# A change to a kernel

A Trainium2 kernel in raw Bass. Each change is traced through the code before it is run; then its result is given, and at the end why.

## The inputs

The reference program's inputs, by name, type and shape:

~~~text
x: float32 [4, 64, 256]
ctx_1024: float32 [4, 1024, 256]
L0_xattn_Wq: float32 [256, 1024]
L0_xattn_Wk: float32 [256, 1024]
L0_xattn_Wv: float32 [256, 1024]
L0_xattn_Wo: float32 [1024, 256]
L0_xattn_bo: float32 [256]
L0_attn_Wq: float32 [256, 256]
L0_attn_Wk: float32 [256, 256]
L0_attn_Wv: float32 [256, 256]
L0_attn_rel_bias_table: float32 [1023, 16]
L0_attn_ln_gamma: float32 [256]
L0_attn_ln_beta: float32 [256]
L0_ffn_Wq: float32 [16, 256, 16]
L0_ffn_Wk: float32 [16, 256, 16]
L0_ffn_Wv: float32 [16, 256, 16]
L0_ffn_gate_W: float32 [256, 8]
L0_ffn_W1: float32 [8, 256, 1024]
L0_ffn_b1: float32 [8, 1024]
L0_ffn_W2: float32 [8, 1024, 256]
L0_ffn_b2: float32 [8, 256]
L0_ffn_ln1_g: float32 [256]
L0_ffn_ln1_b: float32 [256]
L0_ffn_ln2_g: float32 [256]
L0_ffn_ln2_b: float32 [256]
~~~

## The kernel

This version passes the check below. Parts that the changes do not touch are left out, as marked.

~~~python
from contextlib import ExitStack
import concourse.bass as bass
from concourse import mybir
P = 128
ALU = mybir.AluOpType
ACT = mybir.ActivationFunctionType
F32 = mybir.dt.float32
F32R = mybir.dt.float32r
BF16 = mybir.dt.bfloat16
U32 = mybir.dt.uint32
AX_X = mybir.AxisListType.X
EPS = 1e-5
def perceiver_block(nc, a, out):
    NB, NQ, D = a["x"].shape
    NC_ = a["ctx"].shape[1]
    NT = NB * NQ // P
    KD = D // P
    NH = 16
    INNER = a["xattn_Wq"].shape[1]
    DH = INNER // NH
    NPAIR = NH // 2
    HD = D // NH
    HC = P // HD
    JT = NC_ // P
    ROWS = 512
    TG = ROWS // P
    GB = NH * NQ // ROWS
    NG = GB * NB
    NE, _, FF = a["W1"].shape
    FT = FF // P
    TOK = NB * NQ
    XSCALE = float(DH) ** -0.5
    SSCALE = float(D) ** -0.5
    HEADS_G = ROWS // NQ
    assert (NT, KD, NPAIR, JT, TG, GB, FT, TOK) == (2, 2, 8, 8, 4, 2, 8, 256)
    ctx = ExitStack()
    with ctx:
        def sem(name):
            return ctx.enter_context(nc.semaphore(name))
        def sb(stack, name, shape, dt=F32):
            return stack.enter_context(nc.sbuf_tensor(name, shape, dt))
        S = ctx.enter_context(nc.psum_tensor("S", [P, 4, 512], F32))
        T = ctx.enter_context(nc.psum_tensor("T", [P, 2, 512], F32))
        U = ctx.enter_context(nc.psum_tensor("U", [P, 2, 512], F32))
# ... lines 45 to 47 left out
        causal = sb(ctx, "causal", [P, NQ])
        causal_bf = sb(ctx, "causal_bf", [P, NQ], BF16)
        iota8 = sb(ctx, "iota8", [P, NE])
        pw = sb(ctx, "pw", [P, 16])
        xr = sb(ctx, "xr", [P, NT, D])
        xb = sb(ctx, "xb", [P, NT, D])
        xn = sb(ctx, "xn", [P, NT, D])
        xnT = sb(ctx, "xnT", [P, KD, TOK])
        vec = sb(ctx, "vec", [P, 7, D])
        stats = sb(ctx, "stats", [P, NT, 6])
        mv = sb(ctx, "mv", [P, NT, 2])
        rstd = sb(ctx, "rstd", [P, NT])
        self_w = sb(ctx, "self_w", [P, 2, 3, KD, D])
        gate = sb(ctx, "gate", [P, KD, NE])
# ... lines 62 to 64 left out
        small = sb(ctx, "small", [P, NT, 8, 8])
        mx8i = sb(ctx, "mx8i", [P, NT, 8], U32)
        cw = sb(ctx, "cw", [P, NT, NE])
# ... lines 68 to 87 left out
        UT = sb(rb, "UT", [P, KD, NH, TOK])
        Wv = Wq
        OT = Qblk[:, :, :, :, :].rearrange("p b h c q -> p (b h c q)")[:, 0:NPAIR * TOK].rearrange(
# ... lines 91 to 101 left out
        acc = sb(rc, "acc", [P, NT, D])
        y = sb(rc, "y", [P, NT, D])
        xin = sb(rc, "xin", [P, NT, D])
        fin = sb(rc, "fin", [P, NT, D])
        rd = ExitStack()
        qT = sb(rd, "qT", [P, KD, TOK])
        kblk = sb(rd, "kblk", [P, KD, NB, HC, NQ])
        Vblk = sb(rd, "Vblk", [P, NB, NPAIR, 2 * HD])
        E = sb(rd, "E", [P, NT, NH, NQ])
        PT = sb(rd, "PT", [P, NT, NPAIR, P])
        nm = sb(rd, "nm", [P, NT, NH])
        rs = sb(rd, "rs", [P, NT, NH])
        ri = sb(rd, "ri", [P, NT, NH])
        rd.close()
        re_ = ExitStack()
# ... lines 117 to 163 left out
        mv_ok = sem("mv_ok")
        var_ok = sem("var_ok")
        rstd_ok = sem("rstd_ok")
        xn_ok = sem("xn_ok")
# ... lines 168 to 171 left out
        power_ok = sem("power_ok")
# ... lines 173 to 177 left out
        vzero = sem("vzero")
# ... lines 179 to 185 left out
        pt_v = sem("pt_v")
        ao_mm = sem("ao_mm")
        bv_mm = sem("bv_mm")
        y_ok = sem("y_ok")
        xin_ok = sem("xin_ok")
        cbf_ok = sem("cbf_ok")
        yT_mm = sem("yT_mm")
# ... lines 193 to 208 left out
        acc_ok = sem("acc_ok")
        res_ok = sem("res_ok")
        fin_ok = sem("fin_ok")
        def f(t):
            return t.bitcast(F32)
        def bc(t, dim, n):
            t = t.unsqueeze(dim)
            return t.broadcast_to([*t.shape[:dim], n, *t.shape[dim + 1:]])
# ... lines 217 to 224 left out
        def _(sp):
            sp.dma_start(xr[:, :, :], x_v).then_inc(in_x, 16)
            for dst, name in ((ident, "ident"), (headmask, "headmask"), (causal, "causal"), (iota8, "iota8")):
                sp.dma_start(dst[:, :], a[name]).then_inc(in_const, 16)
            sp.dma_start(Wq[:, :, :], a["xattn_Wq"].rearrange("(k p) n -> p k n", p=P)).then_inc(in_Wq, 16)
            sp.dma_start(WkT[:, :, :], a["xattn_WkT"].rearrange("(r p) d -> p r d", p=P)).then_inc(in_WkT, 16)
            sp.dma_start(ctxT_raw[:, :, :], ctxT_v[0]).then_inc(in_ctxT, 16)
            sp.dma_start(ctx_raw[:, :, :], ctx_v[0][:, 0:JT // 2, :]).then_inc(in_ctx, 16)
            for i, name in enumerate(("bo", "gamma", "beta", "g1", "b1n", "g2", "b2n")):
                sp.dma_start(vec[:, i, :], a[name].partition_broadcast(P)).then_inc(in_vec, 16)
            sp.wait_ge(q_mm, 4)
            sp.dma_start(Wv[:, :, :], a["xattn_Wv"].rearrange("(k p) n -> p k n", p=P)).then_inc(in_Wv, 16)
            for s in range(2):
                for i, name in enumerate(("q", "k", "v")):
                    sp.dma_start(self_w[:, s, i, :, :],
                                 a[f"self{s}_{name}"].rearrange("(k p) n -> p k n", p=P)).then_inc(in_later, 16)
            sp.dma_start(gate[:, :, :], a["gate"].rearrange("(k p) n -> p k n", p=P)).then_inc(in_later, 16)
            sp.dma_start(b1T[:, :, :], a["b1"].rearrange("p (e f) -> p e f", e=NE)).then_inc(in_later, 16)
            sp.dma_start(b2[:, :], a["b2"]).then_inc(in_later, 16)
            for i in range(2):
                sp.dma_start(biasT[:, :, i, :], a["biasT"]).then_inc(in_later, 16)
            sp.wait_ge(ctx_lo_ok, JT // 2)
            sp.dma_start(ctx_raw[:, :, :], ctx_v[0][:, JT // 2:JT, :]).then_inc(in_ctx, 16)
            with sp.Fori(0, NB - 1) as b:
                sp.wait_ge(ctxT_lo_ok, b * 4 + 4)
                sp.dma_start(ctxT_raw[:, :, :], ctxT_v[bass.ds(b + 1, 1)].rearrange("o p k n -> p (o k) n")
                             ).then_inc(in_ctxT, 16)
                for half in range(2):
                    sp.wait_ge(ctx_lo_ok, b * JT + JT + half * (JT // 2))
                    sp.dma_start(ctx_raw[:, :, :],
                                 ctx_v[bass.ds(b + 1, 1), :, half * (JT // 2):(half + 1) * (JT // 2), :].rearrange(
                                     "o p j d -> p (o j) d")).then_inc(in_ctx, 16)
            sp.wait_ge(ctxT_lo_ok, 4 * NB)
            sp.dma_start(Wo, a["xattn_Wo"].rearrange("(r p) d -> p r d", p=P)).then_inc(in_Wo, 16)
            sp.wait_ge(wo_mm, NT)
            for e in range(2):
                sp.dma_start(Wraw[:, e, 0, :].rearrange("p (k n) -> p k n", k=KD), W1_v[e]).then_inc(in_W1[e], 16)
                sp.dma_start(Wraw[:, e, 1, :].rearrange("p (k n) -> p k n", k=FT), W2_v[e]).then_inc(in_W2[e], 16)
            with sp.Fori(0, NE // 2 - 1) as turn:
                e = turn * 2
                for i in range(2):
                    sp.wait_ge(w_lo_ok, (e + i) * 8 + 4)
                    sp.dma_start(Wraw[:, i, 0, :].rearrange("p (k n) -> p k n", k=KD),
                                 W1_v[bass.ds(e + (i + 2), 1)].rearrange("o p k n -> p (o k) n")
                                 ).then_inc(in_W1[i], 16)
                    sp.wait_ge(w_lo_ok, (e + i) * 8 + 8)
                    sp.dma_start(Wraw[:, i, 1, :].rearrange("p (k n) -> p k n", k=FT),
                                 W2_v[bass.ds(e + (i + 2), 1)].rearrange("o p k n -> p (o k) n")
                                 ).then_inc(in_W2[i], 16)
            for t in range(NT):
                sp.wait_ge(fin_ok, t + 1)
                sp.dma_start(out_v[:, t, :], fin[:, t, :]).then_inc(stored, 16)
            sp.wait_ge(stored, 16 * NT)
        @block.tensor
        def _(pe):
            mm = nc.tensor.matmul
            def passes3(dst, l_hi, l_lo, r_hi, r_lo, start, stop):
                mm(dst, l_hi, r_hi, start=start, stop=False)
                mm(dst, l_hi, r_lo, start=False, stop=False)
                return mm(dst, l_lo, r_hi, start=False, stop=stop)
            def transpose_rows(stage, src):
                for t in range(NT):
                    pe.wait_ge(xn_ok, NT * stage + t + 1)
                    for k in range(KD):
                        last = nc.tensor.transpose(T[:, t, k * P:(k + 1) * P], src[:, t, k * P:(k + 1) * P],
                                                   ident[:, :])
                    last.then_inc(xnT_mm, 1)
            def absorbed_query(g, b, par):
                for k in range(KD):
                    for r in range(TG):
                        pair = TG * g + r
                        last = mm(S[:, 2 * par + k, r * P:(r + 1) * P], WkT[:, pair, k * P:(k + 1) * P],
                                  Qblk[:, b, pair, :, :] if isinstance(b, int) else
                                  Qblk[:, bass.ds(b, 1), pair, :, :].rearrange("p o c q -> p (o c) q"),
                                  start=True, stop=True)
                last.then_inc(qp_mm, 1)
            def scores(gp, r, par, half):
                for k in range(KD):
                    last = passes3(S[:, 2 * par + half, :], qp_hi[:, gp, k, r * P:(r + 1) * P],
                                   qp_lo[:, gp, k, r * P:(r + 1) * P],
                                   ctxT_hi[:, k, half * 512:(half + 1) * 512],
                                   ctxT_lo[:, k, half * 512:(half + 1) * 512], k == 0, k == KD - 1)
                if half == 1:
                    last.then_inc(sim_ok, 1)
            def transpose_probs(gp, j):
                for r in range(TG):
                    last = nc.tensor.transpose(T[:, j % 2, r * P:(r + 1) * P], probs[:, gp, r, j * P:(j + 1) * P],
                                               ident[:, :])
                last.then_inc(tr_ok, 1)
            def attend(G, b, j):
                pe.wait_ge(pT_lo_ok, G * JT + (j + 1))
                pe.wait_ge(ctx_lo_ok, b * JT + (j + 1))
                if j == 0:
                    pe.wait_ge(ut_a, G + 1)
                    pe.wait_ge(ut_v, G + 1)
                for k in range(KD):
                    last = passes3(U[:, k, :], ctx_hi[:, j, k * P:(k + 1) * P], ctx_lo[:, j, k * P:(k + 1) * P],
                                   pT_hi[:, j % 4, :], pT_lo[:, j % 4, :], j == 0, j == JT - 1)
                last.then_inc(av_ok, 1)
            def group(b, g, ahead):
                G = b * GB + g
# ... lines 326 to 397 left out
            def self_attention(s):
                if s == 0:
                    pe.wait_ge(in_later, 176)
                transpose_rows(s + 1, xn if s == 0 else xin)
                pe.wait_ge(xnT_ok, NT * (s + 2))
                for c in range(KD):
                    for k in range(KD):
                        mm(S[:, 0, c * TOK:(c + 1) * TOK], self_w[:, s, 0, k, c * P:(c + 1) * P], xnT[:, k, :],
                           start=(k == 0), stop=(k == KD - 1))
                for c, dst in ((0, S[:, 1, 0:TOK]), (1, U[:, 0, 0:TOK])):
                    for k in range(KD):
                        last = mm(dst, self_w[:, s, 1, k, c * P:(c + 1) * P], xnT[:, k, :],
                                  start=(k == 0), stop=(k == KD - 1))
                last.then_inc(qk_mm, 1)
                for b in range(NB):
                    for k in range(KD):
                        for c in range(2):
                            last = mm(S[c * NQ:(c + 1) * NQ, 2 + b // 2, (b % 2) * D:(b % 2 + 1) * D],
                                      xnT[:, k, b * NQ:(b + 1) * NQ], self_w[:, s, 2, k, :],
                                      start=(k == 0), stop=(k == KD - 1), skip_group_check=True)
                last.then_inc(v_mm, 1)
                pe.wait_ge(sq_ok, s + 1)
                pe.wait_ge(kb_a, s + 1)
                pe.wait_ge(kb_v, s + 1)
                for t, dst in ((0, T), (1, U)):
                    for c in range(KD):
                        if s == 1:
                            if t == 0 and c == 0:
                                pe.wait_ge(cbf_ok, 1)
                            mm(dst[:, c, :], ident_bf[:, :], bc(causal_bf[:, :], 1, HC), start=True, stop=False,
                               skip_group_check=True)
                        for i in range(2):
                            b = 2 * t + i
                            last = mm(dst[i * NQ:(i + 1) * NQ, c, :], qT[:, c, b * NQ:(b + 1) * NQ],
                                      kblk[:, c, b, :, :], start=(s == 0), stop=True, skip_group_check=True)
                    last.then_inc(sc_mm, 1)
                pe.wait_ge(vb_a, s + 1)
                pe.wait_ge(vb_v, s + 1)
                if s == 0:
                    pe.wait_ge(shift_ok, 1)
                    for pair in range(NPAIR):
                        last = mm(T[:, pair // 4, (pair % 4) * P:(pair % 4 + 1) * P], biasT[:, pair, :, :],
                                  Vblk[:, :, pair, :], start=True, stop=True)
                    last.then_inc(bv_mm, 1)
                for t in range(NT):
                    pe.wait_ge(sexp_ok, NT * s + t + 1)
                    for pair in range(NPAIR):
                        last = nc.tensor.transpose(S[:, 2 * t + pair // 4, (pair % 4) * P:(pair % 4 + 1) * P],
                                                   E[:, t, 2 * pair:2 * pair + 2, :], ident[:, :])
                    last.then_inc(str_mm, 1)
                for t in range(NT):
                    pe.wait_ge(pt_a, NT * s + t + 1)
                    pe.wait_ge(pt_v, NT * s + t + 1)
                    for i in range(2):
                        for pair in range(NPAIR):
                            last = mm(U[i * NQ:(i + 1) * NQ, t, pair * 2 * HD:(pair + 1) * 2 * HD],
                                      PT[:, t, pair, i * NQ:(i + 1) * NQ], Vblk[:, 2 * t + i, pair, :],
                                      start=True, stop=True, skip_group_check=True)
                    last.then_inc(ao_mm, 1)
            self_attention(0)
            self_attention(1)
            for t in range(NT):
                pe.wait_ge(y_ok, t + 1)
                for k in range(KD):
                    last = nc.tensor.transpose(T[:, t, k * P:(k + 1) * P], y[:, t, k * P:(k + 1) * P], ident[:, :])
                last.then_inc(yT_mm, 1)
            def hidden(e, i, f2):
                if f2 == 0:
                    pe.wait_ge(w_lo_ok, e * 8 + 4)
                if not isinstance(e, int) or e > 0:
                    pe.wait_ge(relu_ok, (e - 1) * 4 + (f2 + 1))
                for ft in (2 * f2, 2 * f2 + 1):
                    for k in range(KD):
                        w = slice(k * FF + ft * P, k * FF + (ft + 1) * P)
                        last = passes3(S[:, f2, (ft % 2) * TOK:(ft % 2 + 1) * TOK], Whi[:, i, 0, w], Wlo[:, i, 0, w],
                                       yT_hi[:, k, :], yT_lo[:, k, :], k == 0, k == KD - 1)
                last.then_inc(h_mm, 1)
            def expert_out(e, i, f2):
                dst = (T, U)[i]
                pe.wait_ge(h_lo_ok, e * 4 + (f2 + 1))
                if f2 == 0:
                    pe.wait_ge(w_lo_ok, e * 8 + 8)
                    pe.wait_ge(acc_ok, e * NT + NT)
                for t in range(NT):
                    for ft in (2 * f2, 2 * f2 + 1):
                        w = slice(ft * D, (ft + 1) * D)
                        l_hi = hT_hi[:, i, ft, t * P:(t + 1) * P]
                        l_lo = hT_lo[:, i, ft, t * P:(t + 1) * P]
                        last = passes3(dst[:, t, 0:D], l_hi, l_lo, Whi[:, i, 1, w], Wlo[:, i, 1, w],
                                       ft == 0, ft == FT - 1)
                last.then_inc(eo_mm, 1)
# ... lines 489 to 499 left out
            with pe.Fori(0, NE // 2 - 1) as turn:
                e = turn * 2
                for f2 in range(4):
                    hidden(e + 1, 1, f2)
                    expert_out(e, 0, f2)
                for f2 in range(4):
                    hidden(e + 2, 0, f2)
                    expert_out(e + 1, 1, f2)
            for f2 in range(4):
                hidden(NE - 1, 1, f2)
                expert_out(NE - 2, 0, f2)
            pe.wait_ge(acc_ok, 2 * NT)
            pe.wait_ge(relu_ok, NE * 4)
            for t in range(NT):
                last = nc.tensor.transpose(S[0:NE, 0, t * P:(t + 1) * P], cw[:, t, :], ident[:, :])
# ... lines 515 to 523 left out
        def _(act):
            def copy(dst, src, scale=1.0):
                return nc.scalar.activation(dst, src, ACT.Copy, scale=scale)
            def rows_T(stage):
                for t in range(NT):
                    act.wait_ge(xnT_mm, NT * stage + t + 1)
                    copy(xnT[:, :, t * P:(t + 1) * P],
                         T[:, t, 0:D].rearrange("p (k q) -> p k q", k=KD)).then_inc(xnT_ok, 1)
# ... lines 532 to 534 left out
            def queries(n):
                act.wait_ge(q_mm, n + 1)
                copy(Qblk[0:DH, :, 2 * n:2 * n + 2, 0, :].rearrange("p b r q -> p r b q"),
                     S[0:DH, n, :].rearrange("p (r b q) -> p r b q", r=2, b=NB)).then_inc(q_a, 1)
            for n in range(3):
                queries(n)
            def split_query(G, gp, par):
                act.wait_ge(qp_mm, G + 1)
                copy(qp_hi[:, gp, :, :], S[:, 2 * par:2 * par + 2, :], XSCALE).then_inc(qp_hi_ok, 1)
            def split_ctxT(b):
                act.wait_ge(in_ctxT, b * 16 + 16)
                if not isinstance(b, int) or b > 0:
                    act.wait_ge(sim_ok, b * (GB * TG))
                for n in range(4):
                    k, c = n % 2, n // 2
                    copy(ctxT_hi[:, k, c * 512:(c + 1) * 512],
                         ctxT_raw[:, k, c * 512:(c + 1) * 512]).then_inc(ctxT_hi_ok, 1)
            def exponentials(G, gp, r, par):
                act.wait_ge(max_ok, G * TG + (r + 1))
                nc.scalar.activation(probs[:, gp, r, :], S[:, 2 * par:2 * par + 2, :].rearrange("p a n -> p (a n)"),
                                     ACT.Exp, bias=negmax[:, gp, r:r + 1],
                                     accum_out=rowsum[:, gp, r:r + 1]).then_inc(exp_ok, 1)
            def split_probs(G, j):
                act.wait_ge(tr_ok, G * JT + (j + 1))
                copy(pT_hi[:, j % 4, :], T[:, j % 2, :]).then_inc(pT_hi_ok, 1)
            def group(b, g, ahead):
                G = b * GB + g
# ... lines 562 to 595 left out
            for n in (0, 2):
                act.wait_ge(o_mm, n + 1)
                copy(OT[:, 2 * n:2 * n + 2, :], S[:, n, :].rearrange("p (r t) -> p r t", r=2)).then_inc(o_a, 1)
            def split_weights(e, i, m):
                n16 = (e - i) * 8 + 16 if not isinstance(e, int) else (e // 2) * 16 + 16
                act.wait_ge((in_W1, in_W2)[m][i], n16)
                if not isinstance(e, int) or e >= 2:
                    if m == 0:
                        act.wait_ge(h_mm, (e - 1) * 4)
                    else:
                        act.wait_ge(eo_mm, (e - 1) * 4)
                for n in range(4):
                    copy(Whi[:, i, m, n * 512:(n + 1) * 512], Wraw[:, i, m, n * 512:(n + 1) * 512]
                         ).then_inc(w_hi_ok, 1)
            def self_attention(s):
                rows_T(s + 1)
                act.wait_ge(qk_mm, s + 1)
                copy(qT[:, :, :], S[:, 0, :].rearrange("p (c t) -> p c t", c=KD)).then_inc(sq_ok, 1)
                for h in range(HC):
                    last = copy(kblk[:, 1, :, h, :], U[:, 0, 0:TOK].rearrange("p (b q) -> p b q", b=NB),
                                headmask[:, h:h + 1])
                last.then_inc(kb_a, 1)
                act.wait_ge(v_mm, s + 1)
                act.wait_ge(vzero, 1)
                copy(Vblk[0:NQ, :, :, 0:HD],
                     S[0:NQ, 2:4, :].rearrange("p a (b r c e) -> p (a b) r c e", b=2, r=NPAIR, c=2)[:, :, :, 0, :]
                     ).then_inc(vb_a, 1)
                for m in range(2):
                    split_weights(s, s, m)
                for t in range(NT):
                    act.wait_ge(shift_ok, NT * s + t + 1)
                    nc.scalar.activation(E[:, t, :, :], E[:, t, :, :], ACT.Exp, scale=SSCALE).then_inc(sexp_ok, 1)
                for t in range(NT):
                    act.wait_ge(str_mm, NT * s + t + 1)
                    copy(PT[:, t, 0:4, :],
                         S[:, 2 * t, :].rearrange("p (r q) -> p r q", r=4)).then_inc(pt_a, 1)
            def relu(e, i, f2):
                act.wait_ge(h_mm, e * 4 + (f2 + 1))
                if not isinstance(e, int) or e > 0:
                    act.wait_ge(h_lo_ok, (e - 1) * 4 + (f2 + 1))
                for c in range(2):
                    ft = 2 * f2 + c
                    bias = b1T[:, e, ft:ft + 1] if isinstance(e, int) else b1T[:, bass.ds(e, 1), ft]
                    last = nc.scalar.activation(h32[:, f2, c, :], S[:, f2, c * TOK:(c + 1) * TOK], ACT.Relu,
                                                bias=bias)
                last.then_inc(relu_ok, 1)
            self_attention(0)
            self_attention(1)
            for t in range(NT):
                act.wait_ge(yT_mm, t + 1)
                copy(yT_hi[:, :, t * P:(t + 1) * P],
                     T[:, t, 0:D].rearrange("p (k q) -> p k q", k=KD)).then_inc(yThi_ok, 1)
            act.wait_ge(yTlo_ok, NT)
            copy(yT[:, :, :].rearrange("p k (t q) -> p t k q", t=NT),
                 T[:, :, 0:D].rearrange("p t (k q) -> p t k q", k=KD)).then_inc(yT_ok, 1)
# ... lines 651 to 665 left out
            for f2 in range(4):
                relu(NE - 1, 1, f2)
            act.wait_ge(cT_mm, 1)
            copy(cT[:, :], S[0:NE, 0, 0:TOK]).then_inc(cT_ok, 1)
        @block.vector
        def _(dve):
            count = [0]
            def link(ins):
                count[0] += 1
                ins.then_inc(chain, 1)
                dve.wait_ge(chain, count[0])
            sub = ALU.subtract
            def normalise(n, t, src, dst):
                link(nc.vector.bn_stats(stats[:, t, :], src))
                nc.vector.bn_aggr(mv[:, t, :], stats[:, t, :]).then_inc(mv_ok, 1)
                dve.wait_ge(rstd_ok, n + 1)
                return nc.vector.tensor_scalar(dst, src, mv[:, t, 0:1], rstd[:, t:t + 1], sub, ALU.mult)
            dve.sem_inc(ut_v, 1)
            dve.wait_ge(in_x, 16)
            for t in range(NT):
                normalise(t, t, xr[:, t, :], xn[:, t, :]).then_inc(xn_ok, 1)
            dve.wait_ge(in_const, 64)
            nc.vector.tensor_copy(ident_bf[:, :], ident[:, :])
            nc.vector.tensor_copy(causal_bf[:, :], causal[:, :]).then_inc(cbf_ok, 1)
            def split_ctxT(b):
                for n in range(4):
                    k, c = n % 2, n // 2
                    w = slice(c * 512, (c + 1) * 512)
                    dve.wait_ge(ctxT_hi_ok, b * 4 + (n + 1))
                    nc.vector.tensor_tensor(ctxT_lo[:, k, w], ctxT_raw[:, k, w], f(ctxT_hi[:, k, w]),
                                            sub).then_inc(ctxT_lo_ok, 1)
            dve.wait_ge(qblk_zero, 1)
            for n in range(4):
# ... lines 699 to 701 left out
                nc.vector.tensor_copy(Qblk[DH:P, :, 2 * n:2 * n + 2, 1, :].rearrange("p b r q -> p r b q"),
                                      S[DH:P, n, :].rearrange("p (r b q) -> p r b q", r=2, b=NB)).then_inc(q_v, 1)
            def split_query(G, gp, par):
                dve.wait_ge(qp_hi_ok, G + 1)
                nc.vector.scalar_tensor_tensor(out=qp_lo[:, gp, :, :], in0=S[:, 2 * par:2 * par + 2, :],
                                               scalar=XSCALE, in1=f(qp_hi[:, gp, :, :]), op0=ALU.mult,
                                               op1=sub).then_inc(qp_lo_ok, 1)
            def row_max(G, gp, r, par):
                dve.wait_ge(sim_ok, G * TG + (r + 1))
                nc.vector.tensor_reduce(out=negmax[:, gp, r:r + 1],
                                        in_=S[:, 2 * par:2 * par + 2, :].rearrange("p a n -> p (a n)"),
                                        axis=AX_X, op=ALU.max, negate=True).then_inc(max_ok, 1)
            def row_scale(G, gp, r):
                dve.wait_ge(exp_ok, G * TG + (r + 1))
                nc.vector.reciprocal(rowinv[:, gp, r:r + 1], rowsum[:, gp, r:r + 1]).then_inc(inv_ok, 1)
                dve.wait_ge(inv_ok, G * TG + (r + 1))
                nc.vector.tensor_scalar(probs[:, gp, r, :], probs[:, gp, r, :], rowinv[:, gp, r:r + 1], None,
                                        ALU.mult).then_inc(norm_ok, 1)
            def split_probs(G, j):
                dve.wait_ge(pT_hi_ok, G * JT + (j + 1))
                nc.vector.tensor_tensor(pT_lo[:, j % 4, :], T[:, j % 2, :], f(pT_hi[:, j % 4, :]),
                                        sub).then_inc(pT_lo_ok, 1)
            def group(b, g, ahead):
                G = b * GB + g
# ... lines 726 to 759 left out
            def attention_softmax(s):
                dve.wait_ge(qk_mm, s + 1)
                nc.vector.tensor_tensor(kblk[:, 0, :, :, :],
                                        bc(S[:, 1, 0:TOK].rearrange("p (b q) -> p b q", b=NB), 2, HC),
                                        bc(bc(headmask[:, :], 1, NB), 3, NQ), ALU.mult).then_inc(kb_v, 1)
                dve.wait_ge(v_mm, s + 1)
                dve.wait_ge(vzero, 1)
                nc.vector.tensor_copy(
                    Vblk[NQ:P, :, :, HD:2 * HD],
                    S[NQ:P, 2:4, :].rearrange("p a (b r c e) -> p (a b) r c e", b=2, r=NPAIR, c=2)[:, :, :, 1, :]
                ).then_inc(vb_v, 1)
                for t, src in ((0, T), (1, U)):
                    dve.wait_ge(sc_mm, NT * s + t + 1)
                    sc = src[:, :, :].rearrange("p c (h j) -> p (c h) j", h=HC)
                    link(nc.vector.tensor_reduce(out=nm[:, t, :], in_=sc, axis=AX_X, op=ALU.max))
                    nc.vector.tensor_tensor(E[:, t, :, :], sc, bc(nm[:, t, :], 2, NQ), sub).then_inc(shift_ok, 1)
                for t in range(NT):
                    dve.wait_ge(str_mm, NT * s + t + 1)
                    nc.vector.tensor_copy(PT[:, t, 4:8, :], S[:, 2 * t + 1, :].rearrange(
                        "p (r q) -> p r q", r=4)).then_inc(pt_v, 1)
                for t in range(NT):
                    link(nc.vector.tensor_reduce(out=rs[:, t, :], in_=E[:, t, :, :], axis=AX_X, op=ALU.add))
                    link(nc.vector.reciprocal(ri[:, t, :], rs[:, t, :]))
            def heads_out(s, t):
                dve.wait_ge(ao_mm, NT * s + t + 1)
                link(nc.vector.tensor_tensor(xn[:, t, :].rearrange("p (h e) -> p h e", h=NH),
                                             U[:, t, 0:D].rearrange("p (h e) -> p h e", h=NH),
                                             bc(ri[:, t, :], 2, HD), ALU.mult))
                if s == 0:
                    dve.wait_ge(bv_mm, 1)
                    for i in range(2):
                        half = slice(i * NQ, (i + 1) * NQ)
                        last = nc.vector.tensor_tensor(
                            xn[half, t, :].rearrange("p (r c) -> p r c", r=NPAIR),
                            T[half, :, :].rearrange("p a (r b c) -> p (a r) b c", r=4, b=NB)[:, :, 2 * t + i, :],
                            xn[half, t, :].rearrange("p (r c) -> p r c", r=NPAIR), ALU.add)
                    link(last)
            def statistics(t, src):
                link(nc.vector.bn_stats(stats[:, t, :], src))
                nc.vector.bn_aggr(mv[:, t, :], stats[:, t, :]).then_inc(mv_ok, 1)
            def centred(n, t, src, dst):
                dve.wait_ge(rstd_ok, n + 1)
                return nc.vector.tensor_scalar(dst, src, mv[:, t, 0:1], rstd[:, t:t + 1], sub, ALU.mult)
            dve.wait_ge(xb_ok, NT)
            for t in range(NT):
                dve.wait_ge(wo_mm, t + 1)
                link(nc.vector.tensor_tensor(xr[:, t, :], T[:, t, 0:D], xb[:, t, :], ALU.add))
                statistics(t, xr[:, t, :])
                centred(NT + t, t, xr[:, t, :], xn[:, t, :]).then_inc(xn_ok, 1)
            attention_softmax(0)
            def residual_self(n, t):
                link(centred(n, t, xn[:, t, :], xn[:, t, :]))
                link(nc.vector.tensor_tensor(xn[:, t, :], xn[:, t, :], vec[:, 1, :], ALU.mult))
                link(nc.vector.tensor_tensor(xr[:, t, :], xn[:, t, :], xb[:, t, :], ALU.add))
                statistics(t, xr[:, t, :])
            dve.wait_ge(xbeta_ok, NT)
            heads_out(0, 0)
            statistics(0, xn[:, 0, :])
            residual_self(2 * NT, 0)
            heads_out(0, 1)
            statistics(1, xn[:, 1, :])
            centred(2 * NT + 1, 0, xr[:, 0, :], xin[:, 0, :]).then_inc(xn_ok, 1)
            residual_self(2 * NT + 2, 1)
            centred(2 * NT + 3, 1, xr[:, 1, :], xin[:, 1, :]).then_inc(xn_ok, 1)
            attention_softmax(1)
            dve.wait_ge(xb1_ok, NT)
            for t in range(NT):
                heads_out(1, t)
                statistics(t, xn[:, t, :])
                link(centred(4 * NT + t, t, xn[:, t, :], xn[:, t, :]))
                link(nc.vector.tensor_tensor(xn[:, t, :], xn[:, t, :], vec[:, 3, :], ALU.mult))
                nc.vector.tensor_tensor(y[:, t, :], xn[:, t, :], xb[:, t, :], ALU.add).then_inc(y_ok, 1)
            for t in range(NT):
                dve.wait_ge(yThi_ok, t + 1)
                nc.vector.tensor_tensor(yT_lo[:, :, t * P:(t + 1) * P],
                                        T[:, t, 0:D].rearrange("p (k q) -> p k q", k=KD),
                                        f(yT_hi[:, :, t * P:(t + 1) * P]), sub).then_inc(yTlo_ok, 1)
            def split_weights(e, i, m):
                for n in range(4):
                    w = slice(n * 512, (n + 1) * 512)
                    dve.wait_ge(w_hi_ok, e * 8 + (4 * m + n + 1))
                    nc.vector.tensor_tensor(Wlo[:, i, m, w], Wraw[:, i, m, w], f(Whi[:, i, m, w]),
                                            sub).then_inc(w_lo_ok, 1)
            def split_hidden(e, i, f2):
                dve.wait_ge(h_hi_ok, e * 4 + (f2 + 1))
                nc.vector.tensor_tensor(hT_lo[:, i, 2 * f2:2 * f2 + 2, :], h32[:, f2, :, :],
                                        f(hT_hi[:, i, 2 * f2:2 * f2 + 2, :]), sub).then_inc(h_lo_ok, 1)
            def combine(e, i):
                dve.wait_ge(eo_mm, e * 4 + 4)
                dve.wait_ge(acc_ok, e * NT + 2 * NT)
                for t in range(NT):
                    c = cw[:, t, e:e + 1] if isinstance(e, int) else cw[:, t, bass.ds(e, 1)]
                    nc.vector.scalar_tensor_tensor(out=acc[:, t, :], in0=(T, U)[i][:, t, 0:D], scalar=c,
                                                   in1=acc[:, t, :], op0=ALU.mult, op1=ALU.add).then_inc(acc_ok, 1)
            split_hidden(0, 0, 0)
            split_hidden(0, 0, 1)
            for t in range(NT):
# ... lines 857 to 861 left out
                link(nc.vector.tensor_copy(small[:, t, 3, :], mx8i[:, t, :]))
                nc.vector.tensor_tensor(small[:, t, 1, 1:2], top[:, 1:2], top[:, 0:1], sub).then_inc(gdiff_ok, 1)
            split_hidden(0, 0, 2)
            split_hidden(0, 0, 3)
            for t in range(NT):
# ... lines 867 to 871 left out
                for n in range(2):
                    link(nc.vector.tensor_scalar(small[:, t, 6 + n, :], iota8[:, :], idx[:, n:n + 1],
                                                 w12[:, n:n + 1], ALU.is_equal, ALU.mult))
                link(nc.vector.tensor_tensor(cw[:, t, :], small[:, t, 6, :], small[:, t, 7, :], ALU.add))
                nc.vector.memset(acc[:, t, :], 0.0).then_inc(acc_ok, 2)
            with dve.Fori(0, NE // 2 - 1) as turn:
                e = turn * 2
                for i in range(2):
# ... lines 880 to 888 left out
            dve.wait_ge(b2_mm, 1)
            dve.wait_ge(acc_ok, NT * (NE - 1) + 2 * NT)
            link(nc.vector.tensor_tensor(acc[:, :, :], S[:, 1, :].rearrange("p (t d) -> p t d", t=NT), acc[:, :, :],
                                         ALU.add))
            combine(NE - 1, 1)
            dve.wait_ge(res_ok, NT)
            dve.wait_ge(acc_ok, NT * NE + 2 * NT)
            for t in range(NT):
                link(normalise(5 * NT + t, t, acc[:, t, :], xn[:, t, :]))
                link(nc.vector.tensor_tensor(xn[:, t, :], xn[:, t, :], vec[:, 5, :], ALU.mult))
                nc.vector.tensor_tensor(fin[:, t, :], xn[:, t, :], xb[:, t, :], ALU.add).then_inc(fin_ok, 1)
        @block.gpsimd
        def _(pool):
            count = [0]
            def link(ins):
                count[0] += 1
                ins.then_inc(pchain, 1)
                pool.wait_ge(pchain, count[0])
            calls = [0]
            def inverse_deviation(t):
                pool.wait_ge(mv_ok, calls[0] + 1)
                v = pw[:, calls[0] + 1:calls[0] + 2]
                link(nc.gpsimd.tensor_scalar(v, mv[:, t, 1:2], EPS, 1.0, ALU.add, ALU.mult))
                nc.gpsimd.tensor_tensor(rstd[:, t:t + 1], v, pw[:, 0:1], ALU.pow).then_inc(rstd_ok, 1)
                calls[0] += 1
            nc.gpsimd.memset(pw[:, 0:1], -0.5).then_inc(power_ok, 1)
            pool.wait_ge(power_ok, 1)
            for t in range(NT):
                inverse_deviation(t)
            nc.gpsimd.memset(Qblk[:, :, :, :, :], 0.0).then_inc(qblk_zero, 1)
            def split_ctx(b):
                for j in range(JT):
                    jr = j % (JT // 2)
                    if jr == 0:
                        pool.wait_ge(in_ctx, b * 32 + (16 + 32 * j // JT))
                    if b > 0:
                        pool.wait_ge(av_ok, b * (GB * JT) + (j + 1 - JT))
                    nc.gpsimd.tensor_scalar(ctx_hi[:, j, :], ctx_raw[:, jr, :], 1.0, 1.0, ALU.mult,
                                            ALU.mult).then_inc(ctx_hi_ok, 1)
                    pool.wait_ge(ctx_hi_ok, b * JT + (j + 1))
                    nc.gpsimd.tensor_tensor(ctx_lo[:, j, :], ctx_raw[:, jr, :], f(ctx_hi[:, j, :]),
                                            ALU.subtract).then_inc(ctx_lo_ok, 1)
            for b in range(NB):
                split_ctx(b)
            pool.wait_ge(in_vec, 112)
            for t in range(NT):
                nc.gpsimd.tensor_tensor(xb[:, t, :], xr[:, t, :], vec[:, 0, :], ALU.add).then_inc(xb_ok, 1)
            def split_weights(e):
                for n in range(8):
                    m, w = n // 4, slice((n % 4) * 512, (n % 4 + 1) * 512)
                    pool.wait_ge(w_hi_ok, e * 8 + n + 1)
                    nc.gpsimd.tensor_tensor(Wlo[:, e, m, w], Wraw[:, e, m, w], f(Whi[:, e, m, w]),
                                            ALU.subtract).then_inc(w_lo_ok, 1)
            for t in range(NT):
                inverse_deviation(t)
            pool.wait_ge(wo_mm, NT)
            nc.gpsimd.memset(Vblk[:, :, :, :], 0.0).then_inc(vzero, 1)
            pool.wait_ge(xn_ok, 2 * NT)
            for t in range(NT):
                nc.gpsimd.tensor_tensor(xb[:, t, :], xr[:, t, :], vec[:, 2, :], ALU.add).then_inc(xbeta_ok, 1)
            split_weights(0)
            for t in (0, 0, 1, 1):
                inverse_deviation(t)
            pool.wait_ge(xn_ok, 3 * NT)
            for t in range(NT):
                nc.gpsimd.tensor_tensor(xb[:, t, :], xin[:, t, :], vec[:, 4, :], ALU.add).then_inc(xb1_ok, 1)
            split_weights(1)
            for t in range(NT):
                inverse_deviation(t)
            for t in range(NT):
                pool.wait_ge(y_ok, t + 1)
                link(nc.gpsimd.tensor_tensor(xb[:, t, :], xr[:, t, :], y[:, t, :], ALU.add))
                nc.gpsimd.tensor_tensor(xb[:, t, :], xb[:, t, :], vec[:, 6, :], ALU.add).then_inc(res_ok, 1)
            def split_hidden(e, i, f2):
                pool.wait_ge(relu_ok, e * 4 + (f2 + 1))
                if e >= 2:
                    pool.wait_ge(eo_mm, (e - 2) * 4 + (f2 + 1))
                nc.gpsimd.tensor_scalar(hT_hi[:, i, 2 * f2:2 * f2 + 2, :], h32[:, f2, :, :], 1.0, 1.0, ALU.mult,
                                        ALU.mult).then_inc(h_hi_ok, 1)
# ... lines 968 to 972 left out
def _layouts(np, x, ctx_1024, L0_xattn_Wq, L0_xattn_Wk, L0_xattn_Wv, L0_xattn_Wo, L0_xattn_bo, L0_attn_Wq,
# ... lines 974 to 984 left out
    heads = lambda w: w.transpose(1, 0, 2).reshape(d, -1)
    return {
# ... lines 987 to 997 left out
        "iota8": np.tile(np.arange(ne, dtype=np.float32), (128, 1)),
    }
def kernel(**inputs):
# ... lines 1001 to 1007 left out
    for name, v in laid.items():
        arrays[f"in_{name}"] = v
        args[name] = nc.dram_tensor(f"in_{name}", v.shape, mybir.dt.from_np(v.dtype), kind="ExternalInput").ap()
    out = nc.dram_tensor("out_x", laid["x"].shape, F32, kind="ExternalOutput").ap()
# ... lines 1012 to 1015 left out
~~~

## The check

Each version is built for the chip and then run in the instruction-level simulator with its race detector on. The run must end, and the outputs must be finite and agree with the reference within bounds. A version can fail by a data race, a semaphore race, a deadlock, NaN or inf, wrong values, a read of memory that it has not written, or a refusal by the build. The simulator fills memory that was never written with NaN and refuses most reads of bytes that still belong to an earlier tile.

## Change 1, to the kernel above

~~~diff
--- before.py
+++ after.py
@@ -48,14 +48,14 @@
         causal = sb(ctx, "causal", [P, NQ])
         causal_bf = sb(ctx, "causal_bf", [P, NQ], BF16)
         iota8 = sb(ctx, "iota8", [P, NE])
-        pw = sb(ctx, "pw", [P, 16])
+        pw = sb(ctx, "pw", [P, 1])
         xr = sb(ctx, "xr", [P, NT, D])
         xb = sb(ctx, "xb", [P, NT, D])
         xn = sb(ctx, "xn", [P, NT, D])
         xnT = sb(ctx, "xnT", [P, KD, TOK])
         vec = sb(ctx, "vec", [P, 7, D])
         stats = sb(ctx, "stats", [P, NT, 6])
-        mv = sb(ctx, "mv", [P, NT, 2])
+        mv = sb(ctx, "mv", [P, NT, 3])
         rstd = sb(ctx, "rstd", [P, NT])
         self_w = sb(ctx, "self_w", [P, 2, 3, KD, D])
         gate = sb(ctx, "gate", [P, KD, NE])
@@ -106,11 +106,11 @@
         rd = ExitStack()
         qT = sb(rd, "qT", [P, KD, TOK])
         kblk = sb(rd, "kblk", [P, KD, NB, HC, NQ])
-        Vblk = sb(rd, "Vblk", [P, NB, NPAIR, 2 * HD])
+        Vblk = sb(rd, "Vblk", [P, NB, NPAIR, 2, HD + 1])
+        bvs = sb(rd, "bvs", [P, NT, D])
         E = sb(rd, "E", [P, NT, NH, NQ])
         PT = sb(rd, "PT", [P, NT, NPAIR, P])
         nm = sb(rd, "nm", [P, NT, NH])
-        rs = sb(rd, "rs", [P, NT, NH])
         ri = sb(rd, "ri", [P, NT, NH])
         rd.close()
         re_ = ExitStack()
@@ -186,6 +186,8 @@
         pt_v = sem("pt_v")
         ao_mm = sem("ao_mm")
         bv_mm = sem("bv_mm")
+        bvs_ok = sem("bvs_ok")
+        cw_ok = sem("cw_ok")
         y_ok = sem("y_ok")
         xin_ok = sem("xin_ok")
         cbf_ok = sem("cbf_ok")
@@ -437,7 +439,7 @@
                     pe.wait_ge(shift_ok, 1)
                     for pair in range(NPAIR):
                         last = mm(T[:, pair // 4, (pair % 4) * P:(pair % 4 + 1) * P], biasT[:, pair, :, :],
-                                  Vblk[:, :, pair, :], start=True, stop=True)
+                                  Vblk[:, :, pair, :, 0:HD], start=True, stop=True)
                     last.then_inc(bv_mm, 1)
                 for t in range(NT):
                     pe.wait_ge(sexp_ok, NT * s + t + 1)
@@ -450,8 +452,9 @@
                     pe.wait_ge(pt_v, NT * s + t + 1)
                     for i in range(2):
                         for pair in range(NPAIR):
-                            last = mm(U[i * NQ:(i + 1) * NQ, t, pair * 2 * HD:(pair + 1) * 2 * HD],
-                                      PT[:, t, pair, i * NQ:(i + 1) * NQ], Vblk[:, 2 * t + i, pair, :],
+                            w = slice(pair * 2 * (HD + 1), (pair + 1) * 2 * (HD + 1))
+                            last = mm(U[i * NQ:(i + 1) * NQ, t, w], PT[:, t, pair, i * NQ:(i + 1) * NQ],
+                                      Vblk[:, 2 * t + i, pair, :, :],
                                       start=True, stop=True, skip_group_check=True)
                     last.then_inc(ao_mm, 1)
             self_attention(0)
@@ -502,13 +505,14 @@
                 for f2 in range(4):
                     hidden(e + 1, 1, f2)
                     expert_out(e, 0, f2)
+                pe.wait_ge(cw_ok, NT)
                 for f2 in range(4):
                     hidden(e + 2, 0, f2)
                     expert_out(e + 1, 1, f2)
             for f2 in range(4):
                 hidden(NE - 1, 1, f2)
                 expert_out(NE - 2, 0, f2)
-            pe.wait_ge(acc_ok, 2 * NT)
+            pe.wait_ge(cw_ok, NT)
             pe.wait_ge(relu_ok, NE * 4)
             for t in range(NT):
                 last = nc.tensor.transpose(S[0:NE, 0, t * P:(t + 1) * P], cw[:, t, :], ident[:, :])
@@ -616,8 +620,8 @@
                                 headmask[:, h:h + 1])
                 last.then_inc(kb_a, 1)
                 act.wait_ge(v_mm, s + 1)
-                act.wait_ge(vzero, 1)
-                copy(Vblk[0:NQ, :, :, 0:HD],
+                act.wait_ge(vzero, 3)
+                copy(Vblk[0:NQ, :, :, 0, 0:HD],
                      S[0:NQ, 2:4, :].rearrange("p a (b r c e) -> p (a b) r c e", b=2, r=NPAIR, c=2)[:, :, :, 0, :]
                      ).then_inc(vb_a, 1)
                 for m in range(2):
@@ -625,6 +629,14 @@
                 for t in range(NT):
                     act.wait_ge(shift_ok, NT * s + t + 1)
                     nc.scalar.activation(E[:, t, :, :], E[:, t, :, :], ACT.Exp, scale=SSCALE).then_inc(sexp_ok, 1)
+                if s == 0:
+                    act.wait_ge(bv_mm, 1)
+                    for i in range(2):
+                        half = slice(i * NQ, (i + 1) * NQ)
+                        last = copy(bvs[half, :, :].rearrange("p t (r c) -> p r t c", r=NPAIR),
+                                    T[half, :, :].rearrange("p a (r t i c) -> p (a r) t i c", r=4, t=NT,
+                                                            i=2)[:, :, :, i, :])
+                    last.then_inc(bvs_ok, 1)
                 for t in range(NT):
                     act.wait_ge(str_mm, NT * s + t + 1)
                     copy(PT[:, t, 0:4, :],
@@ -675,15 +687,25 @@
                 ins.then_inc(chain, 1)
                 dve.wait_ge(chain, count[0])
             sub = ALU.subtract
-            def normalise(n, t, src, dst):
+            def statistics(t, src):
                 link(nc.vector.bn_stats(stats[:, t, :], src))
-                nc.vector.bn_aggr(mv[:, t, :], stats[:, t, :]).then_inc(mv_ok, 1)
+                link(nc.vector.bn_aggr(mv[:, t, 0:2], stats[:, t, :]))
+                nc.vector.tensor_scalar(mv[:, t, 2:3], mv[:, t, 1:2], EPS, None, ALU.add).then_inc(mv_ok, 1)
+            def centred(n, t, src, dst):
                 dve.wait_ge(rstd_ok, n + 1)
                 return nc.vector.tensor_scalar(dst, src, mv[:, t, 0:1], rstd[:, t:t + 1], sub, ALU.mult)
+            def scaled_residual(n, t, src, scale, dst):
+                link(nc.vector.scalar_tensor_tensor(out=src, in0=src, scalar=mv[:, t, 0:1], in1=scale, op0=sub,
+                                                    op1=ALU.mult))
+                dve.wait_ge(rstd_ok, n + 1)
+                return nc.vector.scalar_tensor_tensor(out=dst, in0=src, scalar=rstd[:, t:t + 1], in1=xb[:, t, :],
+                                                      op0=ALU.mult, op1=ALU.add)
             dve.sem_inc(ut_v, 1)
             dve.wait_ge(in_x, 16)
             for t in range(NT):
-                normalise(t, t, xr[:, t, :], xn[:, t, :]).then_inc(xn_ok, 1)
+                statistics(t, xr[:, t, :])
+            for t in range(NT):
+                centred(t, t, xr[:, t, :], xn[:, t, :]).then_inc(xn_ok, 1)
             dve.wait_ge(in_const, 64)
             nc.vector.tensor_copy(ident_bf[:, :], ident[:, :])
             nc.vector.tensor_copy(causal_bf[:, :], causal[:, :]).then_inc(cbf_ok, 1)
@@ -763,9 +785,9 @@
                                         bc(S[:, 1, 0:TOK].rearrange("p (b q) -> p b q", b=NB), 2, HC),
                                         bc(bc(headmask[:, :], 1, NB), 3, NQ), ALU.mult).then_inc(kb_v, 1)
                 dve.wait_ge(v_mm, s + 1)
-                dve.wait_ge(vzero, 1)
+                dve.wait_ge(vzero, 3)
                 nc.vector.tensor_copy(
-                    Vblk[NQ:P, :, :, HD:2 * HD],
+                    Vblk[NQ:P, :, :, 1, 0:HD],
                     S[NQ:P, 2:4, :].rearrange("p a (b r c e) -> p (a b) r c e", b=2, r=NPAIR, c=2)[:, :, :, 1, :]
                 ).then_inc(vb_v, 1)
                 for t, src in ((0, T), (1, U)):
@@ -777,29 +799,15 @@
                     dve.wait_ge(str_mm, NT * s + t + 1)
                     nc.vector.tensor_copy(PT[:, t, 4:8, :], S[:, 2 * t + 1, :].rearrange(
                         "p (r q) -> p r q", r=4)).then_inc(pt_v, 1)
-                for t in range(NT):
-                    link(nc.vector.tensor_reduce(out=rs[:, t, :], in_=E[:, t, :, :], axis=AX_X, op=ALU.add))
-                    link(nc.vector.reciprocal(ri[:, t, :], rs[:, t, :]))
             def heads_out(s, t):
                 dve.wait_ge(ao_mm, NT * s + t + 1)
-                link(nc.vector.tensor_tensor(xn[:, t, :].rearrange("p (h e) -> p h e", h=NH),
-                                             U[:, t, 0:D].rearrange("p (h e) -> p h e", h=NH),
+                heads = U[:, t, 0:NH * (HD + 1)].rearrange("p (h e) -> p h e", h=NH)
+                link(nc.vector.reciprocal(ri[:, t, :], heads[:, :, HD]))
+                link(nc.vector.tensor_tensor(xn[:, t, :].rearrange("p (h e) -> p h e", h=NH), heads[:, :, 0:HD],
                                              bc(ri[:, t, :], 2, HD), ALU.mult))
                 if s == 0:
-                    dve.wait_ge(bv_mm, 1)
-                    for i in range(2):
-                        half = slice(i * NQ, (i + 1) * NQ)
-                        last = nc.vector.tensor_tensor(
-                            xn[half, t, :].rearrange("p (r c) -> p r c", r=NPAIR),
-                            T[half, :, :].rearrange("p a (r b c) -> p (a r) b c", r=4, b=NB)[:, :, 2 * t + i, :],
-                            xn[half, t, :].rearrange("p (r c) -> p r c", r=NPAIR), ALU.add)
-                    link(last)
-            def statistics(t, src):
-                link(nc.vector.bn_stats(stats[:, t, :], src))
-                nc.vector.bn_aggr(mv[:, t, :], stats[:, t, :]).then_inc(mv_ok, 1)
-            def centred(n, t, src, dst):
-                dve.wait_ge(rstd_ok, n + 1)
-                return nc.vector.tensor_scalar(dst, src, mv[:, t, 0:1], rstd[:, t:t + 1], sub, ALU.mult)
+                    dve.wait_ge(bvs_ok, 1)
+                    link(nc.vector.tensor_tensor(xn[:, t, :], xn[:, t, :], bvs[:, t, :], ALU.add))
             dve.wait_ge(xb_ok, NT)
             for t in range(NT):
                 dve.wait_ge(wo_mm, t + 1)
@@ -807,28 +815,23 @@
                 statistics(t, xr[:, t, :])
                 centred(NT + t, t, xr[:, t, :], xn[:, t, :]).then_inc(xn_ok, 1)
             attention_softmax(0)
-            def residual_self(n, t):
-                link(centred(n, t, xn[:, t, :], xn[:, t, :]))
-                link(nc.vector.tensor_tensor(xn[:, t, :], xn[:, t, :], vec[:, 1, :], ALU.mult))
-                link(nc.vector.tensor_tensor(xr[:, t, :], xn[:, t, :], xb[:, t, :], ALU.add))
-                statistics(t, xr[:, t, :])
             dve.wait_ge(xbeta_ok, NT)
             heads_out(0, 0)
             statistics(0, xn[:, 0, :])
-            residual_self(2 * NT, 0)
+            link(scaled_residual(2 * NT, 0, xn[:, 0, :], vec[:, 1, :], xr[:, 0, :]))
+            statistics(0, xr[:, 0, :])
             heads_out(0, 1)
+            centred(2 * NT + 1, 0, xr[:, 0, :], xin[:, 0, :]).then_inc(xn_ok, 1)
             statistics(1, xn[:, 1, :])
-            centred(2 * NT + 1, 0, xr[:, 0, :], xin[:, 0, :]).then_inc(xn_ok, 1)
-            residual_self(2 * NT + 2, 1)
+            link(scaled_residual(2 * NT + 2, 1, xn[:, 1, :], vec[:, 1, :], xr[:, 1, :]))
+            statistics(1, xr[:, 1, :])
             centred(2 * NT + 3, 1, xr[:, 1, :], xin[:, 1, :]).then_inc(xn_ok, 1)
             attention_softmax(1)
             dve.wait_ge(xb1_ok, NT)
             for t in range(NT):
                 heads_out(1, t)
                 statistics(t, xn[:, t, :])
-                link(centred(4 * NT + t, t, xn[:, t, :], xn[:, t, :]))
-                link(nc.vector.tensor_tensor(xn[:, t, :], xn[:, t, :], vec[:, 3, :], ALU.mult))
-                nc.vector.tensor_tensor(y[:, t, :], xn[:, t, :], xb[:, t, :], ALU.add).then_inc(y_ok, 1)
+                scaled_residual(4 * NT + t, t, xn[:, t, :], vec[:, 3, :], y[:, t, :]).then_inc(y_ok, 1)
             for t in range(NT):
                 dve.wait_ge(yThi_ok, t + 1)
                 nc.vector.tensor_tensor(yT_lo[:, :, t * P:(t + 1) * P],
@@ -872,8 +875,8 @@
                 for n in range(2):
                     link(nc.vector.tensor_scalar(small[:, t, 6 + n, :], iota8[:, :], idx[:, n:n + 1],
                                                  w12[:, n:n + 1], ALU.is_equal, ALU.mult))
-                link(nc.vector.tensor_tensor(cw[:, t, :], small[:, t, 6, :], small[:, t, 7, :], ALU.add))
-                nc.vector.memset(acc[:, t, :], 0.0).then_inc(acc_ok, 2)
+                nc.vector.tensor_tensor(cw[:, t, :], small[:, t, 6, :], small[:, t, 7, :], ALU.add).then_inc(cw_ok, 1)
+            dve.wait_ge(cw_ok, NT)
             with dve.Fori(0, NE // 2 - 1) as turn:
                 e = turn * 2
                 for i in range(2):
@@ -894,9 +897,9 @@
             dve.wait_ge(res_ok, NT)
             dve.wait_ge(acc_ok, NT * NE + 2 * NT)
             for t in range(NT):
-                link(normalise(5 * NT + t, t, acc[:, t, :], xn[:, t, :]))
-                link(nc.vector.tensor_tensor(xn[:, t, :], xn[:, t, :], vec[:, 5, :], ALU.mult))
-                nc.vector.tensor_tensor(fin[:, t, :], xn[:, t, :], xb[:, t, :], ALU.add).then_inc(fin_ok, 1)
+                statistics(t, acc[:, t, :])
+            for t in range(NT):
+                scaled_residual(5 * NT + t, t, acc[:, t, :], vec[:, 5, :], fin[:, t, :]).then_inc(fin_ok, 1)
         @block.gpsimd
         def _(pool):
             count = [0]
@@ -907,11 +910,9 @@
             calls = [0]
             def inverse_deviation(t):
                 pool.wait_ge(mv_ok, calls[0] + 1)
-                v = pw[:, calls[0] + 1:calls[0] + 2]
-                link(nc.gpsimd.tensor_scalar(v, mv[:, t, 1:2], EPS, 1.0, ALU.add, ALU.mult))
-                nc.gpsimd.tensor_tensor(rstd[:, t:t + 1], v, pw[:, 0:1], ALU.pow).then_inc(rstd_ok, 1)
+                nc.gpsimd.tensor_tensor(rstd[:, t:t + 1], mv[:, t, 2:3], pw[:, :], ALU.pow).then_inc(rstd_ok, 1)
                 calls[0] += 1
-            nc.gpsimd.memset(pw[:, 0:1], -0.5).then_inc(power_ok, 1)
+            nc.gpsimd.memset(pw[:, :], -0.5).then_inc(power_ok, 1)
             pool.wait_ge(power_ok, 1)
             for t in range(NT):
                 inverse_deviation(t)
@@ -942,7 +943,11 @@
             for t in range(NT):
                 inverse_deviation(t)
             pool.wait_ge(wo_mm, NT)
-            nc.gpsimd.memset(Vblk[:, :, :, :], 0.0).then_inc(vzero, 1)
+            nc.gpsimd.memset(Vblk[:, :, :, :, :], 0.0).then_inc(vzero, 1)
+            pool.wait_ge(vzero, 1)
+            for c in range(2):
+                nc.gpsimd.memset(Vblk[c * NQ:(c + 1) * NQ, :, :, c, HD:HD + 1], 1.0).then_inc(vzero, 1)
+            nc.gpsimd.memset(acc[:, :, :], 0.0).then_inc(acc_ok, 2 * NT)
             pool.wait_ge(xn_ok, 2 * NT)
             for t in range(NT):
                 nc.gpsimd.tensor_tensor(xb[:, t, :], xr[:, t, :], vec[:, 2, :], ALU.add).then_inc(xbeta_ok, 1)
~~~

### Trace

1. The hunks, in order.
- `pw` becomes [P,1]; `mv` becomes [P,2,3].
- `Vblk` becomes [P,4,8,2,17]; `bvs` [P,2,256] is new; `rs` goes.
- New semaphores `bvs_ok`, `cw_ok`.
- The bias matmul reads `Vblk[:, :, pair, :, 0:HD]` into T.
- The output matmuls write 34 columns a pair into U.
- PE waits on `cw_ok` inside the expert loop and before the `cw` transposes.
- ACT waits `vzero` 3, writes slot 0 of `Vblk`, and copies T into `bvs` when s == 0.
- DVE gets `statistics`, `centred`, `scaled_residual`; the first normalisation is split into two loops.
- DVE waits `vzero` 3 and writes slot 1; the row sums go; `heads_out` takes them from U and adds `bvs`.
- The residual sequences and the final norm use `scaled_residual`.
- The `cw` add increments `cw_ok`; the DVE memset of `acc` goes.
- Pool raises `mv[:, t, 2:3]` to a power, writes ones into `Vblk`, zeroes `acc`.

2. Sizes. `GB = 16*NQ/512 = 2` gives NQ = 64, so NB = 4; D = 256 and HD = 16. The changed tensors grow by about 2 KiB a partition in sum; some allocations are left out, so no total can be formed.

3. Does the ones column give the row sum? `PT[:, t, pair, :]` is the transpose of two heads of E, so partition c*64+j holds head 2*pair+c, key j. Column 16 of slot c is 1.0 on partitions c*64 to c*64+63 and 0 elsewhere. Pair 0 writes U columns 0:34, pair 3 102:136, pair 7 238:272, inside one 512-column bank. Head h starts at 17*h, which is what `U[:, t, 0:272]` split by h=16 reads, with the sum at index 16. Every matmul has `start=True`; the Trainium skill, "PSUM — Partial Sum Buffer", says this clears bits and not data, so earlier pairs keep their values. The reciprocal and the multiply each take one PSUM input, and the reciprocal is linked before `ri` is read.

4. `vzero`. Pool zeroes `Vblk` (1), waits for 1, then writes ones twice (2, 3). All three increments are needed to reach 3. ACT and DVE wait for 3, and PE reads after `vb_a` and `vb_v`. The copies touch only `0:HD`, so the ones survive into s = 1.

5. `bvs`. T column (pair%4)*128 + b*32 + c*16 + e, with b = 2t+i, matches `(r t i c)` with r=4, t=2, i=2, c=32. Both sides are [64, 8, 2, 32]. The two halves cover all 128 partitions. Is T shared with another engine at that time? `bv_mm` follows `shift_ok` 1, the last DVE read of T; PE then writes S and U. The next T write is `transpose_rows(2, xin)`, waiting `xn_ok` 5, raised after `heads_out(0, 0)` has passed `dve.wait_ge(bvs_ok, 1)`. Only the second copy carries `bvs_ok`; the same skill page states that the ScalarE queue is strict FIFO and that attached increments fire on completion. No cycle: `bv_mm` needs only `vb_a`, `vb_v` and `shift_ok` 1, all raised before ACT reaches the wait.

6. Removed row-sum block: it held only `link` waits on `chain`, counted at trace time. E is now read by PE alone after the exponent. The removed `bv_mm` wait on DVE is replaced by `bvs_ok`.

7. `mv_ok` against `rstd_ok`. Pool call k waits `mv_ok` k+1 and raises `rstd_ok` to k+1.
- Calls 0, 1: two `statistics`, then `centred` waits 1 and 2.
- Calls 2, 3: unchanged order, waits 3 and 4.
- Calls 4 to 7 use t = 0, 0, 1, 1. DVE raises 5 (xn 0) and waits 5; raises 6 (xr 0) and waits 6 in `centred(5)`; raises 7 (xn 1) and waits 7; raises 8 (xr 1) and waits 8. The t values agree.
- Calls 8, 9: waits 9 and 10.
- Final: raises 11 and 12, waits 11 and 12. The matching Pool calls are not printed.

Can `mv[:, 0, 2:3]` be rewritten while Pool reads it? The second `statistics(0, ...)` comes after the wait for `rstd_ok` 5 and a link. Can Pool overwrite `rstd[:, 0]` early? Call 5 needs `mv_ok` 6, raised after the linked reader; call 8 needs 9, many links after `centred(5)`.

8. Same-engine neighbours in `scaled_residual`. The mean comes from a linked `bn_aggr`; the in-place write of `src` follows a linked `bn_stats` and is itself linked before the second instruction. The value is (x − mean)·gamma·rstd + xb, the earlier formula reordered. All SBUF operands start at partition 0. `xb` is rewritten by Pool after `xn_ok` 6 and after `y_ok` t+1, both later than the reads. In the final norm `acc` is altered in place after `acc_ok` 20 = 4 + 8·2, and `xb` is read after `res_ok` 2.

9. `acc_ok` now has two writers. Pool adds 4 once. `combine(0, 0)` waits for 4 before adding anything, so 2 and 4 can be met only by Pool's increment, and later values come from DVE alone. `expert_out` waits 2e+2: e = 2 needs 6, the end of `combine(0)`; e = 7 needs 16, the end of `combine(5)`, the previous reader of U. The memset follows `pool.wait_ge(wo_mm, NT)`, the point at which the cross-attention work has ended. What lay under `acc` earlier is in lines left out. `acc` is allocated before `rd`, so `rd` and `re_` do not cover it.

10. What order is lost by the early increment? `expert_out(0, 0, 0)` used to wait for the DVE memset after gating; now only `h_lo_ok` 1 holds it. The last printed earlier readers of T, on DVE and on ACT, are the `yT_lo` subtractions and the `yT` copy. The subtractions precede `split_hidden(0, 0, 0)` on DVE; the copy precedes the relu calls on ACT, which feed `h_hi_ok` and then `h_lo_ok`. Both are ordered. For U, expert 1 sits behind the new `pe.wait_ge(cw_ok, NT)`. The PSUM tensor that holds the gate logits is in lines left out.

11. `cw_ok`. It reaches 2 after both adds. DVE waits for it before `combine` reads `cw`, and PE before the transposes. Can the loop wait deadlock? DVE issues all four `split_hidden(0, ...)` before the adds and needs nothing from PE beyond that wait. In turns 1 and 2 it passes at once.

12. Weighing. No printed line shows a fault: layouts, counts and waits agree. The riskiest new access is the first write of T by `expert_out(0, 0, 0)`, closed for the printed readers by `pe.wait_ge(h_lo_ok, e * 4 + (f2 + 1))`; next is the ACT read of T, closed by `bvs_ok`. The remaining risk is a race with the unprinted gating reads, then a refusal of the strided matmul operand. The version is expected to pass.

Verdict before the run: it passes the check (chance of passing: 70 in 100).

### Result

The version failed with a data race.

~~~text
RaceCondition: Serialization hazard (Pool instruction with Q7 core 0 writing SBUF partitions 64-79 then Pool instruction with Q7 core 4 writing SBUF partitions 64-79): the earlier instruction is Pool instruction #80 and engine Pool is only synchronized with Pool instructions through #78 when the current instruction issues; two Q7 cores both reading, or both writing, the same 16 SBUF partitions at the same time can corrupt data and hang the Pool engine (seen on trn2 hardware). Make the Pool engine wait for the earlier instruction's completion before it issues the current one.
Earlier instruction:
I-3156 :  PL Memset out=[dt.float32@Vblk_set+69665:[[1088, 64], [34, 32]]] mode=Const constant=1065353216  update:S[vzero]++1
Current instruction:
I-3157 :  PL Memset out=[dt.float32@acc_set:[[512, 128], [1, 512]]] mode=Const constant=0  update:S[acc_ok]+=4
~~~

## Trying a fix

The message names Pool instruction #80, the second ones memset into `Vblk` (c = 1), which starts at partition 64 and covers 64 partitions. Cores are counted from that start, so core 0 writes partitions 64-79. The next instruction, the memset of `acc`, starts at partition 0, so core 4 writes 64-79. The only earlier wait, `pool.wait_ge(vzero, 1)`, covers the zeroing of `Vblk`, #78. The change set this off by adding the half-range memset directly before a full-range one. The c = 0 memset starts at 0 and keeps the core numbering, and the two ones memsets share no partition. A repair can have Pool await #80, whose increment brings `vzero` to 3, before it issues the `acc` memset. Every other printed Pool compute instruction starts at partition 0, so no other printed place needs it.

~~~diff
--- before.py
+++ after.py
@@ -948,4 +948,5 @@
             for c in range(2):
                 nc.gpsimd.memset(Vblk[c * NQ:(c + 1) * NQ, :, :, c, HD:HD + 1], 1.0).then_inc(vzero, 1)
+            pool.wait_ge(vzero, 3)
             nc.gpsimd.memset(acc[:, :, :], 0.0).then_inc(acc_ok, 2 * NT)
             pool.wait_ge(xn_ok, 2 * NT)
~~~

`vzero` is raised only by the three `Vblk` memsets, each by 1, so a wait for 3 requires #80 to have finished and depends on no other engine. No count changes and no cycle can form. The remaining risk is a second fault hidden by the first: the bytes under `acc` before its earlier memset, or the left-out gating reads of PSUM now that `acc_ok` is raised early. That risk is moderate, and passing remains likely. Chance of passing: 83 in 100.

The patched version passed the check.

The run confirms that the added `pool.wait_ge(vzero, 3)` clears the reported hazard and that no further fault shows in the simulator; the patched version was not run on a chip. It is a real ordering and cures the fault. It gives up the overlap of the `acc` memset with the memsets of ones on Pool and keeps the whole change. The printed lines show no other place to mend.

## Why change 1 failed

The deciding rule comes from the message: two Q7 cores must not both read, or both write, the same 16 SBUF partitions at once. Here both write, and it makes no difference that the tensors differ. The Trainium skill, "GPSIMD Engine Reference", agrees that consecutive Pool instructions are no barrier between cores. Before the change the zero fill of `Vblk` covered all partitions from 0, and `acc` was zeroed on DVE. The message reports corruption and hangs on trn2.

The trace in hindsight. Step 4 visited the lines but only counted: "Pool zeroes `Vblk` (1), waits for 1, then writes ones twice (2, 3)." Step 9 placed the `acc` memset only after `pool.wait_ge(wo_mm, NT)`. Neither looked at the two as neighbours on Pool or asked whether writes to different tensors need an order. The print showed the signs: `Vblk[c * NQ:(c + 1) * NQ, ...]` at c = 1 starts at partition 64, while every printed Pool compute instruction of the original kernel starts at partition 0, and no wait stood between that memset and the `acc` memset.

Step 12, "No printed line shows a fault", is false. Step 10's "the copy precedes the relu calls on ACT" holds although the first of those calls are not printed: the lines from `def relu(e, i, f2):` down to the copy are printed and call it nowhere. Step 10's "now only `h_lo_ok` 1 holds it" is not exact: at f2 == 0 the printed `expert_out` also waits for `w_lo_ok` 8 and `acc_ok` 2. The order it argues for T does not depend on this. The semaphore counts and column ranges recount correctly. The risks named in step 12, the gating reads and the strided matmul operand, are untouched by the repair, and the patched version passed in the simulator.

To carry over. The Q7 cores are counted from the start partition of the operand. When a change adds or moves a Pool compute instruction, compare its start partitions with those of the Pool instructions before and after it that may still be running. If different cores would both read, or both write, the same 16 SBUF partitions, the later instruction must be issued only after the earlier one has completed, even when the tensors differ.
